# A change to a kernel

A Trainium2 kernel in Tile for eight cores. Each change is traced through the code before it is run; then its result is given, and at the end why.

## The inputs

From the reference program:

~~~python
kernel_name = 'mk_decoder_preln_d1_seqx_r4_f9f6ab'
~~~

The reference program's inputs, by name, type and shape, before any split over the cores:

~~~text
x: bfloat16 [8, 256, 256]
ctx_1024: bfloat16 [8, 256, 256]
L0_attn_Wq: bfloat16 [256, 256]
L0_attn_bq: bfloat16 [256]
L0_attn_Wk: bfloat16 [256, 256]
L0_attn_bk: bfloat16 [256]
L0_attn_Wv: bfloat16 [256, 256]
L0_attn_bv: bfloat16 [256]
L0_attn_Wo: bfloat16 [256, 256]
L0_attn_bo: bfloat16 [256]
L0_xattn_Wq: bfloat16 [256, 256]
L0_xattn_Wk: bfloat16 [256, 256]
L0_xattn_Wv: bfloat16 [256, 256]
L0_xattn_Wfc: bfloat16 [256, 256]
L0_ffn_gamma: bfloat16 [256]
L0_ffn_beta: bfloat16 [256]
L0_ffn_Wg: bfloat16 [8, 256]
L0_ffn_W1: bfloat16 [8, 256, 1024]
L0_ffn_b1: bfloat16 [8, 1024]
L0_ffn_W2: bfloat16 [8, 1024, 256]
L0_ffn_b2: bfloat16 [8, 256]
~~~

## The kernel

This version passes the check below.

~~~python
import numpy as np
import ml_dtypes
from concourse import bass, mybir
from concourse.libnrt import TRN2_NUM_CORES_PER_NODE as NODE
from concourse.libnrt import PhysicalAddress, get_dma_mask_from_physical, logical_to_physical_core_id
from concourse.kernels.custom_comms.operand import DstId, remote_transfer
F32 = mybir.dt.float32
BF = mybir.dt.bfloat16
I32 = mybir.dt.int32
U32 = mybir.dt.uint32
AF = mybir.ActivationFunctionType
OP = mybir.AluOpType
AX = mybir.AxisListType
ET = mybir.EngineType
P = 128
EPS = 1e-5
W = 256
def input_shard_spec():
    ax = ("core_a", "core_b", "hbm")
    return {"x": (ax, None, None), "ctx_1024": (ax, None, None)}
def kernel(tc, ins, outs):
    nc = tc.nc
    with (
        tc.sbuf_pool(name="sb", bufs=1) as sb,
        tc.sbuf_pool(name="rot", bufs=4) as rot,
        tc.psum_pool(name="ps", bufs=6) as ps,
    ):
        body(tc, nc, ins, outs[0], sb, rot, ps)
def body(tc, nc, ins, out, sb, rot, ps):
    V, S, G, T, SY = nc.vector, nc.scalar, nc.gpsimd, nc.tensor, nc.sync
    g = lambda n: ins["L0_" + n]
    cb_ = np.zeros((P, 392), np.float32)
    cb_[:, 0:128] = np.eye(128)
    cb_[:, 128:256] = np.kron(np.eye(8), np.ones((16, 16)))
    cb_[:, 256:264] = np.kron(np.eye(8), np.ones((16, 1)))
    cb_[:, 264:392] = np.triu(np.ones((128, 128)), 1)
    cdram = nc.inline_tensor(cb_.astype(ml_dtypes.bfloat16), name="consts_bf")
    iodram = nc.inline_tensor(np.tile(np.arange(1, W + 1), (P, 1)).astype(ml_dtypes.bfloat16), name="consts_io")
    def bank(dt=F32, shape=None):
        return ps.tile(shape or [P, 512], dt, name="bank", tag="bank")
    def ld(eng, name, shape, src, dt=BF):
        t = sb.tile(shape, dt, name=name)
        eng.dma_start(out=t[:], in_=src)
        return t
    nat = lambda ap: ap.rearrange("(t p) d -> p t d", p=P)
    row = lambda ap: ap.rearrange("(o d) -> o d", o=1)
    S.preload_act_table_set("natural_log_exp_and_others")
    pid = nc.partition_id()
    with tc.manual_schedule():
        def ldT(name, src):
            t = sb.tile([P, 2, 256], BF, name=name)
            SY.dma_start_transpose(out=t[:], in_=src)
            return t
        xs = ld(SY, "xs", [P, 2, 256], nat(ins["x"][0, :, :]))
        cst = ld(S, "cst", [P, 392], cdram[:, :])
        ident, ltri = cst[:, 0:128], cst[:, 264:392]
        wk_n = ld(SY, "wk_n", [P, 2, 256], nat(g("attn_Wk")[:, :]))
        wv_n = ld(SY, "wv_n", [P, 2, 256], nat(g("attn_Wv")[:, :]))
        wq_n = ld(SY, "wq_n", [P, 2, 256], nat(g("attn_Wq")[:, :]))
        cx = ld(SY, "cx", [P, 2, 256], nat(ins["ctx_1024"][0, :, :]))
        wkv = sb.tile([P, 2, 2, 256], BF, name="wkv")
        SY.dma_start(out=wkv[:, :, 0, :], in_=nat(g("xattn_Wk")[:, :]))
        SY.dma_start(out=wkv[:, :, 1, :], in_=nat(g("xattn_Wv")[:, :]))
        wo_n = ld(SY, "wo_n", [P, 2, 256], nat(g("attn_Wo")[:, :]))
        woT = ldT("woT", g("attn_Wo")[:, :])
        qm = sb.tile([P, 2, 2, 256], BF, name="qm")
        SY.dma_start(out=qm[:, :, 0, :], in_=nat(g("xattn_Wq")[:, :]))
        wfc = sb.tile([P, 2, 264], BF, name="wfc")
        SY.dma_start(out=wfc[:, :, 0:256], in_=nat(g("xattn_Wfc")[:, :]))
        wxT = ldT("wxT", g("xattn_Wq")[:, :])
        wfT = ldT("wfT", g("xattn_Wfc")[:, :])
        iota = ld(SY, "iota", [P, W], iodram[:, :])
        ones = sb.tile([P, 512], BF, name="ones")
        V.memset(ones[:], 1.0)
        brow = sb.tile([P, 4, 256], BF, name="brow")
        V.memset(brow[:], 0.0)
        vin = sb.tile([P, 256], BF, name="vin")
        V.memset(vin[:], 0.0)
        b2n = sb.tile([P, 256], BF, name="b2n")
        V.memset(b2n[:], 0.0)
        b1t = sb.tile([P, 8, P], BF, name="b1t")
        V.memset(b1t[:], 0.0)
        def brow_ld(i, n):
            G.dma_start(out=brow[0:1, i, :], in_=row(g(n)[:]))
        brow_ld(0, "attn_bk")
        brow_ld(2, "attn_bv")
        brow_ld(1, "attn_bq")
        w1 = [sb.tile([P, 2, 1024], BF, name=f"w1_{e}") for e in range(8)]
        w2 = [sb.tile([P, 8, 256], BF, name=f"w2_{e}") for e in range(8)]
        b7 = sb.tile([P, 256], BF, name="b7")
        for e in range(8):
            if e == 5:
                SY.dma_start(out=b7[:], in_=g("ffn_b2")[7:8, :].to_broadcast([P, 256]))
            SY.dma_start(out=w1[e][:], in_=g("ffn_W1")[e, :, :].rearrange("(k p) f -> p k f", p=P))
            SY.dma_start(out=w2[e][:], in_=g("ffn_W2")[e, :, :].rearrange("(k p) d -> p k d", p=P))
        onef = sb.tile([P, P], F32, name="onef")
        V.memset(onef[:], 1.0)
        boc = sb.tile([P, 256], BF, name="boc")
        ye = [sb.tile([P, 2, W], BF, name=f"ye{i}") for i in range(2)]
        yT = sb.tile([P, 2, 512 + W], BF, name="yT")
        hh = [sb.tile([P, 8, W], BF, name=f"hh{i}") for i in range(2)]
        y7 = sb.tile([P, 2, 256], BF, name="y7")
        every = sb.tile([P, 8, 512], BF, name="every")
        fsel = sb.tile([P, 8, W], BF, name="fsel")
        V.memset(boc[:], 0.0)
        def warm(n):
            pw = bank()
            for _ in range(n):
                T.matmul(pw[:], ones[:, 0:P], ones[:], start=True, stop=True)
        def T2(name, w=256, dt=BF):
            return sb.tile([P, 2, w], dt, name=name)
        mhalf = sb.tile([P, 2], F32, name="mhalf")
        G.memset(mhalf[:], -0.5)
        def cb(name, val):
            t = sb.tile([P, 1], F32, name=name)
            V.memset(t[:], float(val))
            return t[:]
        LN16 = float(0.5 * np.log(65536.0))
        c_eps, c_eps10, c_den = cb("c_eps", EPS), cb("c_eps10", 1e-10 / 1.00001), cb("c_den", 1e-6)
        def rsq(dst, src, bias, tag):
            l = rot.tile(list(src.shape), F32, name="l", tag="rsq" + tag)
            S.activation(l[:], src, AF.Ln, bias=bias)
            S.activation(dst, l[:], AF.Exp, scale=-0.5)
        def transp(src):
            pt = bank(BF, [P, 2, 256])
            for t in range(2):
                for k in range(2):
                    T.transpose(pt[:, k, t * P:(t + 1) * P], src[:, t, k * P:(k + 1) * P], ident)
            return pt
        warm(7)
        mv = sb.tile([P, 2, 2], F32, name="mv")
        rstd = sb.tile([P, 2], F32, name="rstd")
        h, xc = T2("h"), T2("xc")
        hT = sb.tile([P, 2, 2, P], BF, name="hT")
        wkT = T2("wkT")
        sts = []
        for t in range(2):
            st = rot.tile([P, 6], F32, name="st")
            V.bn_stats(st[:], xs[:, t, :])
            sts.append(st)
        for t in range(2):
            V.bn_aggr(mv[:, t, :], sts[t][:])
        rsq(rstd[:], mv[:, :, 1], c_eps, "a")
        brow_ld(3, "attn_bo")
        G.dma_start(out=vin[0:8, :], in_=g("ffn_Wg")[:, :])
        G.dma_start(out=vin[8:9, :], in_=row(g("ffn_gamma")[:]))
        G.dma_start(out=vin[9:10, :], in_=row(g("ffn_beta")[:]))
        G.dma_start(out=b2n[0:8, :], in_=g("ffn_b2")[:, :])
        G.dma_start(out=b1t[0:8, :, :], in_=g("ffn_b1")[:, :].rearrange("e (k f) -> k e f", f=P))
        G.memset(yT[:], 0.0)
        G.memset(y7[:], 0.0)
        for t in range(2):
            V.tensor_scalar(xc[:, t, :], xs[:, t, :], mv[:, t, 0:1], None, OP.subtract)
        wqT, wvT, cT = T2("wqT"), T2("wvT"), T2("cT")
        pt = transp(wk_n)
        S.copy(wkT[:], pt[:])
        pt = transp(wv_n)
        S.copy(wvT[:], pt[:])
        for t in range(2):
            V.tensor_scalar(h[:, t, :], xc[:, t, :], rstd[:, t:t + 1], None, OP.mult)
        for t in range(2):
            ph_ = bank(BF, [P, 2, P])
            for k in range(2):
                T.transpose(ph_[:, k, :], h[:, t, k * P:(k + 1) * P], ident)
            (V.tensor_copy if t == 0 else S.copy)(hT[:, t, :, :], ph_[:])
        pt = transp(wq_n)
        V.tensor_copy(wqT[:], pt[:])
        small = ps.tile([P, 256], F32, name="small", tag="small", bufs=1)
        o1 = ones[:, 0:P]
        kr, ke, vs, qr, qe = T2("kr"), T2("ke"), T2("vs"), T2("qr"), T2("qe")
        m_ = sb.tile([P, 256], F32, name="phi_m")
        r_ = sb.tile([P, 256], F32, name="phi_r")
        rq = T2("phi_q", dt=F32)
        pk = []
        for t in range(2):
            pk.append(bank())
            for k in range(2):
                T.matmul(pk[t][:, 0:256], hT[:, t, k, :], wkT[:, k, :], start=(k == 0), stop=False)
            T.matmul(pk[t][:, 0:256], o1, brow[:, 0, :], start=False, stop=True)
        ptc = transp(cx)
        pv = [bank(F32, [P, 256]) for _ in range(2)]
        for t in range(2):
            for k in range(2):
                T.matmul(pv[t][:], hT[:, t, k, :], wvT[:, k, :], start=(k == 0), stop=False)
            T.matmul(pv[t][:], o1, brow[:, 2, :], start=False, stop=True)
        for k in range(2):
            for c in range(2):
                T.matmul(small[:, k:k + 1], wo_n[:, c, k * P:(k + 1) * P], ones[:, 0:1], start=(c == 0), stop=(c == 1))
        pq = [bank(F32, [P, 256]) for _ in range(2)]
        for m in range(2):
            for k in range(2):
                T.matmul(pq[m][:], wqT[:, k, m * P:(m + 1) * P], hT[:, :, k, :], start=(k == 0), stop=False)
            T.matmul(pq[m][:], brow[:, 1, m * P:(m + 1) * P], ones[:, 0:256], start=False, stop=True)
        for k in range(2):
            T.matmul(small[:, 16 + k * 10:26 + k * 10], vin[:, k * P:(k + 1) * P], ident[:, 0:10], start=True, stop=True)
        wom = sb.tile([P, 2], F32, name="wom")
        cols = sb.tile([P, 2, 10], F32, name="cols")
        V.tensor_scalar(m_[:], pk[0][:, 0:256], 0.0, None, OP.min)
        S.activation(r_[:], pk[1][:, 0:256], AF.Relu, scale=-1.0)
        V.tensor_scalar(kr[:, 0, :], pk[0][:, 0:256], 0.0, None, OP.max)
        S.activation(ke[:, 0, :], m_[:], AF.Exp)
        S.activation(ke[:, 1, :], r_[:], AF.Exp, scale=-1.0)
        V.tensor_scalar(kr[:, 1, :], pk[1][:, 0:256], 0.0, None, OP.max)
        V.tensor_copy(vs[:, 0, :], pv[0][:])
        S.copy(vs[:, 1, :], pv[1][:])
        V.tensor_copy(cT[:], ptc[:])
        bom = sb.tile([1, 1], F32, name="bom")
        junkb = sb.tile([1, 256], F32, name="junkb")
        V.scalar_tensor_tensor(junkb[:], brow[0:1, 3, :], 1.0 / 256, ones[0:1, 0:256], OP.mult, OP.mult, accum_out=bom[:])
        for m in range(2):
            S.activation(rq[:, m, :], pq[m][:], AF.Relu, scale=-1.0)
        for m in range(2):
            S.activation(qe[:, m, :], rq[:, m, :], AF.Exp, scale=-1.0)
        V.tensor_scalar(wom[:], small[:, 0:2], 1.0 / 256, None, OP.mult)
        V.tensor_scalar(qr[:, 0, :], pq[0][:], 0.0, None, OP.max)
        V.tensor_scalar(boc[0:1, :], brow[0:1, 3, :], bom[:], None, OP.subtract)
        S.activation(qr[:, 1, :], pq[1][:], AF.Relu)
        kvm = sb.tile([P, 2, 2, P], BF, name="kvm")
        pz = bank(F32, [P, 512])
        kparts = [(x, t) for t in range(2) for x in (kr, ke)]
        for m in range(2):
            mm = slice(m * P, (m + 1) * P)
            for i, (x, t) in enumerate(kparts):
                T.matmul(pz[:, 256 + m:257 + m], x[:, t, mm], ones[:, 0:1], start=(i == 0), stop=(i == 3))
            for i, (x, t) in enumerate(kparts):
                T.matmul(pz[:, mm], x[:, t, mm], vs[:, t, mm], start=(i == 0), stop=(i == 3))
        pc = [bank() for _ in range(2)]
        for t in range(2):
            for k in range(2):
                T.matmul(pc[t][:], cT[:, k, t * P:(t + 1) * P], wkv[:, k, :, :].rearrange("p a b -> p (a b)"), start=(k == 0), stop=(k == 1))
        mask = cst[:, 128:256]
        zs = sb.tile([P, 2], F32, name="zs")
        V.tensor_copy(zs[:], pz[:, 256:258])
        for m in range(2):
            V.tensor_tensor(kvm[:, m, 0, :], pz[:, m * P:(m + 1) * P], mask, OP.mult)
            V.tensor_scalar(kvm[:, m, 1, :], mask, zs[:, m:m + 1], None, OP.mult)
        wocT = T2("wocT")
        for k in range(2):
            G.tensor_scalar(wocT[:, k, :], woT[:, k, :], wom[:, k:k + 1], None, OP.subtract)
        nk = sb.tile([P, 2], F32, name="nk")
        nkm = sb.tile([P, 2], F32, name="nkm")
        rk = sb.tile([P, 2], BF, name="rk")
        for t in range(2):
            junk = rot.tile([P, 256], F32, name="junk")
            S.activation(junk[:], pc[t][:, 0:256], AF.Square, accum_out=nk[:, t:t + 1])
        vvs = []
        for t in range(2):
            vv = rot.tile([P, 256], F32, name="vv")
            V.tensor_copy(vv[:], pc[t][:, 256:512])
            vvs.append(vv)
        V.tensor_scalar(nkm[:], nk[:], 1e-24, None, OP.max)
        V.tensor_copy(cols[:], small[:, 16:36].rearrange("p (k e) -> p k e", k=2))
        G.tensor_tensor(rk[:], nkm[:], mhalf[:], OP.pow)
        pns = []
        for m in range(2):
            pn = bank(F32, [P, 2, 256])
            for j in (1, 0):
                for x in (qe, qr):
                    T.matmul(pn[:, j, :], kvm[:, m, j, :], x[:, m, :], start=(x is qe), stop=(x is qr))
            pns.append(pn)
        oT = T2("oT")
        den, rd = T2("den", dt=F32), T2("rd", dt=F32)
        for m in range(2):
            S.activation(den[:, m, :], pns[m][:, 1, :], AF.Ln, bias=c_den)
        for m in range(2):
            S.activation(rd[:, m, :], den[:, m, :], AF.Exp, scale=-1.0)
        prod = T2("prod")
        V.tensor_tensor(prod[:, 0, :], pc[0][:, 0:256], vvs[0][:], OP.mult)
        V.tensor_tensor(prod[:, 1, :], pc[1][:, 0:256], vvs[1][:], OP.mult)
        gam = sb.tile([P, 2], F32, name="gam")
        gb = sb.tile([P, 2, 16], F32, name="gb")
        G.tensor_scalar(gam[:], cols[:, :, 8], float(1.00001 ** -0.5), None, OP.mult)
        bet = cols[:, :, 9]
        for k in range(2):
            G.tensor_scalar(gb[:, k, 0:8], cols[:, k, 0:8], gam[:, k:k + 1], None, OP.mult)
            G.tensor_scalar(gb[:, k, 8:16], cols[:, k, 0:8], cols[:, k, 9:10], None, OP.mult)
        G.tensor_copy(fsel[:], ident[:, 0:8].unsqueeze(2).to_broadcast([P, 8, W]))
        G.memset(hh[1][:], 0.0)
        for y in ye:
            G.memset(y[:], 0.0)
        pa = ps.tile([P, 2, 256], F32, name="pa", tag="acc", bufs=1)
        for t in range(2):
            T.matmul(pa[:, t, :], ident, xs[:, t, :], start=(t == 0), stop=False, skip_group_check=True)
            T.matmul(pa[:, t, :], ident, cx[:, t, :], start=False, stop=False, skip_group_check=True)
            T.matmul(pa[:, t, :], o1, brow[:, 3, :], start=False, stop=False, skip_group_check=True)
        xT, xsq = T2("x1cT"), T2("xsq")
        pxs = []
        for c in range(2):
            px = bank()
            for t in range(2):
                T.matmul(px[:, t * P:(t + 1) * P], xc[:, t, c * P:(c + 1) * P], ident, start=(t == 0), stop=False, skip_group_check=True)
            pxs.append(px)
        for m in range(2):
            for t in range(2):
                T.matmul(small[:, 96 + m:97 + m], prod[:, t, m * P:(m + 1) * P], rk[:, t:t + 1], start=(t == 0), stop=(t == 1))
        for c in range(2):
            T.matmul(pxs[c][:, 0:256], boc[:, c * P:(c + 1) * P], ones[:, 0:256], start=False, stop=False, skip_group_check=True)
        V.tensor_tensor(oT[:, 0, :], pns[0][:, 0, :], rd[:, 0, :], OP.mult)
        kvc = sb.tile([P, 2], F32, name="kvc")
        V.tensor_copy(kvc[:], small[:, 96:98])
        wxqT = T2("wxqT")
        for m in range(2):
            V.tensor_scalar(wxqT[:, m, :], wxT[:, m, :], kvc[:, m:m + 1], None, OP.mult)
        V.tensor_tensor(oT[:, 1, :], pns[1][:, 0, :], rd[:, 1, :], OP.mult)
        for k in range(2):
            T.matmul(small[:, 48:64], onef[:], gb[:, k, :], start=(k == 0), stop=(k == 1))
        for k in range(2):
            T.matmul(small[:, 208 + k * 8:216 + k * 8], b2n[:, k * P:(k + 1) * P], ident[:, 0:8], start=True, stop=True)
        pms = []
        for c in range(2):
            pm_ = bank()
            for m in range(2):
                T.matmul(pm_[:, 0:256], wxqT[:, m, c * P:(c + 1) * P], wfc[:, m, 0:256], start=(m == 0), stop=(m == 1))
            pms.append(pm_)
        for m in range(2):
            for c in range(2):
                T.matmul(pxs[c][:, 0:256], wocT[:, m, c * P:(c + 1) * P], oT[:, m, :], start=False, stop=(m == 1), skip_group_check=True)
        V.tensor_copy(xT[:, 0, :], pxs[0][:, 0:256])
        S.copy(xT[:, 1, :], pxs[1][:, 0:256])
        V.tensor_copy(qm[:, 0, 1, :], pms[0][:, 0:256])
        S.copy(qm[:, 1, 1, :], pms[1][:, 0:256])
        for c in range(2):
            V.tensor_tensor(xsq[:, c, :], xT[:, c, :], xT[:, c, :], OP.mult)
        gsb = sb.tile([P, 16], F32, name="gsb")
        cbias = gsb[:, 8:16]
        x2 = T2("x2", dt=F32)
        z = T2("z")
        mv2 = sb.tile([P, 2, 2], F32, name="mv2")
        nq = sb.tile([P, 2], F32, name="nq")
        rn = sb.tile([P, 2], F32, name="rn")
        s2 = sb.tile([P, 2], F32, name="s2")
        s3 = sb.tile([P, 2], F32, name="s3")
        lg = T2("lg", 8, F32)
        r0 = T2("r0", 8, F32)
        poq, pom = bank(F32, [P, 2, 256]), bank(F32, [P, 2, 256])
        for t in range(2):
            for c in range(2):
                T.matmul(poq[:, t, :], xT[:, c, t * P:(t + 1) * P], qm[:, c, 0, :], start=(c == 0), stop=(c == 1))
        for u in range(2):
            for c in range(2):
                T.matmul(small[:, 104 + u:105 + u], xsq[:, c, u * P:(u + 1) * P], ones[:, 0:1], start=(c == 0), stop=(c == 1))
        for t in range(2):
            for m in range(2):
                T.matmul(pa[:, t, :], oT[:, m, t * P:(t + 1) * P], woT[:, m, :], start=False, stop=(m == 1), skip_group_check=True)
        for t in range(2):
            for c in range(2):
                T.matmul(pom[:, t, :], xT[:, c, t * P:(t + 1) * P], qm[:, c, 1, :], start=(c == 0), stop=(c == 1))
        y1 = T2("y1", dt=F32)
        gcen = sb.tile([P, 2, 8], F32, name="gcen")
        gT = sb.tile([P, 2, 2, 8], BF, name="gT")
        ve1 = sb.tile([P, 2], F32, name="ve1")
        iv1 = sb.tile([P, 2], F32, name="iv1")
        lb1 = sb.tile([P, 2], F32, name="lb1")
        V.tensor_scalar(ve1[:], small[:, 104:106], 1.0 / 256, EPS, OP.mult, OP.add)
        V.reciprocal(iv1[:], ve1[:])
        V.tensor_copy(gsb[:], small[:, 48:64])
        for k in range(2):
            V.scalar_tensor_tensor(gcen[:, k, :], gsb[:, 0:8], -1.0 / 256, gb[:, k, 0:8], OP.mult, OP.add)
        V.tensor_copy(gT[:, 0, :, :], gcen[:])
        V.tensor_tensor(gT[:, 1, :, :], gcen[:], gT[:, 0, :, :], OP.subtract)
        for t in range(2):
            junk = rot.tile([P, 256], F32, name="junk")
            S.activation(junk[:], poq[:, t, :], AF.Square, accum_out=nq[:, t:t + 1])
            V.tensor_scalar(nq[:, t:t + 1], nq[:, t:t + 1], iv1[:, t:t + 1], 1e-24, OP.mult, OP.max)
        S.activation(lb1[:], ve1[:], AF.Ln)
        V.tensor_scalar(lb1[:], lb1[:], -0.5, LN16, OP.mult, OP.add)
        for t in range(2):
            S.activation(rn[:, t:t + 1], nq[:, t:t + 1], AF.Ln, scale=65536.0)
        for t in range(2):
            S.activation(rn[:, t:t + 1], rn[:, t:t + 1], AF.Exp, scale=-0.5, bias=lb1[:, t:t + 1])
        S.copy(y1[:], pa[:])
        for m in range(2):
            for j in range(2):
                for k in range(2):
                    T.matmul(small[:, 64 + m * 8:72 + m * 8], wfT[:, k, m * P:(m + 1) * P], gT[:, j, k, :], start=(j + k == 0), stop=(j + k == 2))
        V.tensor_copy(wfc[:, :, 256:264], small[:, 64:80].rearrange("p (m e) -> p m e", m=2))
        warm(2)
        mg = sb.tile([P, 2, 8], BF, name="mg")
        pmg = small[:, 224:240].rearrange("p (c e) -> p c e", c=2)
        for c in range(2):
            for m in range(2):
                T.matmul(pmg[:, c, :], wxqT[:, m, c * P:(c + 1) * P], wfc[:, m, 256:264], start=(m == 0), stop=(m == 1))
        V.tensor_copy(mg[:], pmg)
        warm(2)
        pr = small[:, 112:144].rearrange("p (t e) -> p t e", t=2)
        for t in range(2):
            tt = slice(t * P, (t + 1) * P)
            for j in range(2):
                for k in range(2):
                    T.matmul(pr[:, t, 0:8], cT[:, k, tt], gT[:, j, k, :], start=(j + k == 0), stop=False)
            for j in range(2):
                for k in range(2):
                    T.matmul(pr[:, t, 0:8], xT[:, k, tt], gT[:, j, k, :], start=False, stop=(j + k == 2))
            for k in range(2):
                T.matmul(pr[:, t, 8:16], xT[:, k, tt], mg[:, k, :], start=(k == 0), stop=(k == 1))
        warm(12)
        sts = [rot.tile([P, 6], F32, name="st") for _ in range(2)]
        for t in range(2):
            V.scalar_tensor_tensor(x2[:, t, :], pom[:, t, :], rn[:, t:t + 1], y1[:, t, :], OP.mult, OP.add)
        for t in range(2):
            V.bn_stats(sts[t][:], x2[:, t, :])
        V.tensor_copy(r0[:], pr[:, :, 0:8])
        for t in range(2):
            V.bn_aggr(mv2[:, t, :], sts[t][:])
        rsq(s2[:], mv2[:, :, 1], c_eps10, "b")
        for t in range(2):
            V.scalar_tensor_tensor(r0[:, t, :], pr[:, t, 8:16], rn[:, t:t + 1], r0[:, t, :], OP.mult, OP.add)
        nms = sb.tile([P, 2], F32, name="nms")
        V.scalar_tensor_tensor(nms[:], mv2[:, :, 0], -1.0, s2[:], OP.mult, OP.mult)
        S.activation(z[:, 0, :], x2[:, 0, :], AF.Identity, scale=s2[:, 0:1], bias=nms[:, 0:1])
        S.preload_act_table_set("gelu_apprx_tanh_and_others")
        G.tensor_scalar(z[:, 1, :], x2[:, 1, :], s2[:, 1:2], nms[:, 1:2], OP.mult, OP.add)
        a3 = sb.tile([P, 2], F32, name="a3")
        c3 = sb.tile([P, 2], F32, name="c3")
        G.tensor_scalar(a3[:], mv2[:, :, 1], EPS, None, OP.add)
        G.tensor_tensor(s3[:], a3[:], mhalf[:], OP.pow)
        G.tensor_scalar(a3[:], s3[:], 1.0, None, OP.add)
        G.tensor_tensor(c3[:], s3[:], mv2[:, :, 0], OP.mult)
        G.tensor_scalar(c3[:], c3[:], -1.0, None, OP.mult)
        mx = T2("mx", 8, F32)
        ix = T2("ix", 8, U32)
        io8 = sb.tile([P, 8], F32, name="io8")
        V.tensor_scalar(io8[:], iota[:, 0:8], -1.0, None, OP.add)
        for t in range(2):
            V.scalar_tensor_tensor(lg[:, t, :], r0[:, t, :], s2[:, t:t + 1], cbias, OP.mult, OP.add)
        for t in range(2):
            V.max(mx[:, t, :], lg[:, t, :])
        for t in range(2):
            V.max_index(ix[:, t, :], mx[:, t, :], lg[:, t, :])
        io8b = io8[:].unsqueeze(1).to_broadcast([P, 2, 8])
        oh = sb.tile([P, 2, 2, 8], F32, name="oh")
        for j in range(2):
            V.tensor_tensor(oh[:, j, :, :], io8b, ix[:, :, j:j + 1].to_broadcast([P, 2, 8]), OP.is_equal)
        cs = T2("cs", 24)
        sel = cs[:, :, 16:24]
        V.tensor_tensor(sel, oh[:, 0, :, :], oh[:, 1, :, :], OP.add)
        pp = small[:, 160:208]
        T.matmul(pp[:, 0:8], ltri, sel[:, 0, :], start=True, stop=True)
        T.matmul(pp[:, 8:16], ltri, sel[:, 1, :], start=True, stop=False)
        T.matmul(pp[:, 8:16], ones[:, 0:P], sel[:, 0, :], start=False, stop=True)
        for t in range(2):
            T.matmul(pp[:, 16:24], ones[:, 0:P], sel[:, t, :], start=(t == 0), stop=(t == 1))
        pos = T2("pos", 8, F32)
        ci = sb.tile([1, 8], I32, name="ci")
        ci2 = sb.tile([1, 8], I32, name="ci2")
        V.tensor_scalar(ci[0:1, 0:8], pp[0:1, 16:24], 1.0, None, OP.max)
        V.scalar_tensor_tensor(pos[:], pp[:, 0:16].rearrange("p (t e) -> p t e", t=2), 1.0, sel, OP.add, OP.mult)
        warm(3)
        WHY = "sums of 0/1 selections of this core's 256 tokens"
        engs = {"pe": (T, ET.PE), "act": (S, ET.Activation), "dve": (V, ET.DVE)}
        r1, r2, rB = {}, {}, {}
        def load_counts(key):
            eng, et = engs[key]
            k1, kw, k2 = eng.to_reg(1), eng.to_reg(W), eng.to_reg(2)
            _, cnt = nc.values_load_multi_w_load_instructions(ci[0:1, :], engines=[et], min_val=1, max_val=256, skip_runtime_bounds_check_because=WHY)
            for e in range(8):
                r1[key, e], r2[key, e] = eng.shape_register(e), eng.shape_register(8 + e)
            u = [(k1, k1)] * 3
            def move(*es):
                eng.move_shape(
                    [r[key, e] for e in es for r in (r1, r2)],
                    [s for e in es for s in ([(k1, cnt[e])] + u, [(k1, cnt[e]), (kw, k2)] + u[:2])],
                )
            def rest():
                for e in (1, 3, 5):
                    move(e, e + 1)
                move(7)
                if key != "act":
                    rB[key] = eng.shape_register(16)
                    eng.move_shape([rB[key]], [[(k1, (cnt[7] + 127) // 128 * 255 - 254)] + u])
            move(0)
            return rest
        def d1(ap, key, e):
            return ap.shape_from_register(r1[key, e])
        def d2(ap, key, e):
            return ap.shape_from_register(r2[key, e])
        acc = [None, None]
        def onehot(e, eng):
            pm_ = rot.tile([P, 2, W], BF, name="pm", bufs=6)
            for t in range(2):
                eng.tensor_scalar(pm_[:, t, :], iota[:], pos[:, t, e:e + 1], None, OP.is_equal)
            return pm_
        def gather_mm(e, pm_):
            px = [bank(F32, [P, W]) for _ in range(2)]
            for k in range(2):
                for t in range(2):
                    T.matmul(d1(px[k][:], "pe", e), z[:, t, k * P:(k + 1) * P], d1(pm_[:, t, :], "pe", e), start=(t == 0), stop=(t == 1))
            return px
        def gather_ev(e, px):
            xg = rot.tile([P, 2, W], BF, name="xg", bufs=2)
            V.tensor_scalar(d1(xg[:, 0, :], "dve", e), d1(px[0][:], "dve", e), gam[:, 0:1], bet[:, 0:1], OP.mult, OP.add)
            S.activation(d1(xg[:, 1, :], "act", e), d1(px[1][:], "act", e), AF.Identity, scale=gam[:, 1:2], bias=bet[:, 1:2])
            return xg
        def l1(e, xg, b):
            ph = bank(F32, [P, 2, W])
            T.matmul(d2(ph[:], "pe", e), b1t[:, e, :], d2(fsel[:, 2 * b:2 * b + 2, :], "pe", e), start=True, stop=False, skip_group_check=True)
            for j in range(2):
                f = 2 * b + j
                for k in range(2):
                    T.matmul(d1(ph[:, j, :], "pe", e), w1[e][:, k, f * P:(f + 1) * P], d1(xg[:, k, :], "pe", e), start=False, stop=(k == 1), skip_group_check=True)
            S.activation(d2(hh[e % 2][:, 2 * b:2 * b + 2, :], "act", e), d2(ph[:], "act", e), AF.Gelu_apprx_tanh)
        def l2(e, py, d):
            for f in range(8):
                T.matmul(d1(py[:, d, :], "pe", e), w2[e][:, f, d * P:(d + 1) * P], d1(hh[e % 2][:, f, :], "pe", e), start=(f == 0), stop=(f == 7))
        def y_ev(e, py, d):
            S.activation(d1(ye[e % 2][:, d, :], "act", e), d1(py[:, d, :], "act", e), AF.Identity, bias=b2c[:, d, e:e + 1])
        def place(e):
            V.tensor_copy(yT[:, :, bass.ds(off[e], W)], ye[e % 2][:])
        ys = sb.tile([P, 4, 256], BF, name="ys")
        GT = sb.tile([P, 6, 2, P], BF, name="GT")
        ex = T2("ex", 8, F32)
        ssum = sb.tile([P, 2], F32, name="ssum")
        dn = sb.tile([P, 2], F32, name="dn")
        gt = sb.tile([P, 2, 2], F32, name="gt")
        g7 = sb.tile([P, 2], F32, name="g7")
        posc = sb.tile([P, 2, 2, 2], F32, name="posc")
        pw = [T2(f"pw{i}", W) for i in range(3)]
        res = T2("res", dt=F32)
        b2c = T2("b2c", 8, F32)
        def prefix():
            V.tensor_tensor_scan(cs[:, 0, 1:9], ones[:, 0:8], cs[:, 0, 16:24], 0.0, OP.mult, OP.add)
            V.tensor_tensor_scan(cs[:, 1, 1:9], ones[:, 0:8], cs[:, 1, 16:24], 0.0, OP.mult, OP.add)
        th = T2("th", 8, F32)
        def softmax_a():
            V.tensor_tensor(th[:], mx[:], mx[:, :, 0:1].to_broadcast([P, 2, 8]), OP.subtract)
        def softmax_b():
            V.tensor_scalar(ex[:], th[:], -1.0, 1.0, OP.mult, OP.add)
            V.reciprocal(ex[:], ex[:])
            V.scalar_tensor_tensor(ex[:], th[:], 1.0, ex[:], OP.add, OP.mult)
            V.tensor_reduce(ssum[:], ex[:], AX.X, OP.add)
        def gates_a():
            offs = sb.tile([P, 8], F32, name="offs")
            pq2 = T2("pq2", 8, F32)
            pr2 = sb.tile([P, 2, 2, 7], F32, name="pr2")
            V.scalar_tensor_tensor(dn[:], ssum[:], 1e-9, ex[:, :, 1], OP.mult, OP.add)
            V.tensor_copy(offs[:], pp[:, 24:32])
            V.tensor_scalar(dn[:], dn[:], 1.0, None, OP.add)
            V.tensor_tensor(pq2[:], pos[:], offs[:].unsqueeze(1).to_broadcast([P, 2, 8]), OP.add)
            V.reciprocal(gt[:, 0, :], dn[:])
            for j in range(2):
                V.tensor_tensor(pr2[:, j, :, :], pq2[:, :, 0:7], oh[:, j, :, 0:7], OP.mult)
            V.tensor_tensor(gt[:, 1, :], gt[:, 0, :], ex[:, :, 1], OP.mult)
            V.tensor_reduce(posc[:, 0, :, :], pr2[:], AX.X, OP.add)
            V.tensor_scalar(posc[:, 1, :, :], posc[:, 0, :, :], -256.0, None, OP.add)
        def gates_b():
            g8 = sb.tile([P, 2], F32, name="g8")
            V.tensor_tensor(g7[:], oh[:, 0, :, 7], gt[:, 0, :], OP.mult)
            V.tensor_tensor(g8[:], oh[:, 1, :, 7], gt[:, 1, :], OP.mult)
            V.tensor_tensor(g7[:], g7[:], g8[:], OP.add)
        def scat(i, t):
            if True:
                tmp = rot.tile([P, 2, W], BF, name="ptmp", bufs=4)
                for j in range(2):
                    V.tensor_scalar(tmp[:, j, :], iota[:], posc[:, i, j, t:t + 1], gt[:, j, t:t + 1], OP.is_equal, OP.mult)
                G.tensor_tensor(pw[i][:, t, :], tmp[:, 0, :], tmp[:, 1, :], OP.add)
        def scat_last():
            for t in range(2):
                V.tensor_scalar(pw[2][:, t, :], iota[:], pos[:, t, 7:8], g7[:, t:t + 1], OP.is_equal, OP.mult)
        def scat_t(i):
            pt = bank(BF, [P, 2, 2, P])
            for j in range(2):
                for t in range(2):
                    T.transpose(pt[:, j, t, :], pw[i][:, t, j * P:(j + 1) * P], ident)
            S.copy(GT[:, 2 * i:2 * i + 2, :, :], pt[:])
        def back(i):
            pt = bank(BF, [P, 2, 256])
            for j in range(2):
                for d in range(2):
                    T.transpose(pt[:, j, d * P:(d + 1) * P], yT[:, d, (2 * i + j) * P:(2 * i + j + 1) * P], ident)
            V.tensor_copy(ys[:, 2 * i:2 * i + 2, :], pt[:])
        def accum(t, j, src, start=False, stop=False):
            T.matmul(acc[t][:], GT[:, j, t, :], src, start=start, stop=stop, skip_group_check=True)
        V.memset(cs[:, :, 0:1], 0.0)
        pm = [None] * 8
        pm[0] = onehot(0, V)
        rest = load_counts("pe")
        px = gather_mm(0, pm[0])
        warm(1)
        rest()
        rest = load_counts("dve")
        rest_a = load_counts("act")
        xg = gather_ev(0, px)
        rest()
        rest_a()
        pm[1] = onehot(1, V)
        for e in range(4, 8):
            pm[e] = onehot(e, G)
        G.memset(every[:, 0, 0:16], 0.0)
        for e in range(8):
            l1(e, xg, 0)
            l1(e, xg, 1)
            if e < 7:
                px = gather_mm(e + 1, pm[e + 1])
                xgn = gather_ev(e + 1, px)
            if e == 0:
                V.tensor_copy(b2c[:], small[:, 208:224].rearrange("p (k e) -> p k e", k=2))
                prefix()
                softmax_a()
                pm[2] = onehot(2, V)
            if e == 2:
                gates_a()
            if e in (3, 5):
                for t in range(2):
                    scat(e // 2 - 1, t)
            if e == 3:
                for t in range(2):
                    G.tensor_scalar(res[:, t, :], x2[:, t, :], a3[:, t:t + 1], c3[:, t:t + 1], OP.mult, OP.add)
            if e == 4:
                gates_b()
                scat_last()
            if e > 0:
                py = bank(F32, [P, 2, W])
                l2(e - 1, py, 0)
            if e < 7:
                l1(e, xg, 2)
            if e == 1:
                for t in range(2):
                    T.matmul(pp[:, 24:32], ones[:, 0:P], cs[:, t, 0:8], start=(t == 0), stop=(t == 1))
                V.tensor_copy(ci2[0:1, :], pp[0:1, 24:32])
                _, off = nc.values_load_multi_w_load_instructions(ci2[0:1, :], engines=[ET.DVE], min_val=0, max_val=512, skip_runtime_bounds_check_because=WHY)
                pm[3] = onehot(3, V)
            if e > 0:
                l2(e - 1, py, 1)
                for d in range(2):
                    y_ev(e - 1, py, d)
                place(e - 1)
            if e == 7:
                l1(e, xg, 2)
            l1(e, xg, 3)
            if e == 0:
                S.activation(th[:], th[:], AF.Tanh, scale=0.5)
            if e == 1:
                softmax_b()
            if e == 5:
                scat_t(0)
            if e == 6:
                scat_t(2)
            if e == 7:
                scat_t(1)
            xg = xgn
        pd = [bank(F32, [P, P]) for _ in range(2)]
        def l2_last(fs):
            for f in fs:
                for d in range(2):
                    T.matmul(pd[d][:], hh[1][:, f, 0:P], w2[7][:, f, d * P:(d + 1) * P], start=(f == 0), stop=(f == 7))
        dB = lambda ap, key: ap.shape_from_register(rB[key])
        l2_last(range(4))
        back(0)
        back(1)
        l2_last((4, 5))
        pe_ = bank(F32, [P, 256])
        T.matmul(dB(pe_[:], "pe"), fsel[:, 7, 0:P], dB(b2n[:], "pe"), start=True, stop=False)
        for f in range(8):
            T.matmul(dB(pe_[:], "pe"), hh[1][:, f, P:2 * P], dB(w2[7][:, f, :], "pe"), start=False, stop=(f == 7))
        l2_last((6, 7))
        for t in range(2):
            acc[t] = ps.tile([P, 256], F32, name="acc", tag=("acc", "small")[t], bufs=1)
        V.tensor_copy(dB(y7[:, 1, :], "dve"), dB(pe_[:], "dve"))
        for d in range(2):
            V.tensor_tensor(y7[:, 0, d * P:(d + 1) * P], pd[d][:], b7[:, d * P:(d + 1) * P], OP.add)
        fin = T2("fin")
        for t in range(2):
            for j in range(4):
                accum(t, j, ys[:, j, :], start=(j == 0))
            T.matmul(dB(acc[t][:], "pe"), GT[:, 5, t, :], dB(y7[:, 1, :], "pe"), start=False, stop=False, skip_group_check=True)
            accum(t, 4, y7[:, 0, :], stop=True)
            V.tensor_tensor(fin[:, t, :], acc[t][:], res[:, t, :], OP.add)
    with tc.collective(replica_groups=[list(range(8))], shared_outs=[every[:]], sems=7) as cc:
        send_to_rank0(tc, cc, every, fin)
    store = lambda eng, b, src: eng.dma_start(out=out[b, :, :].rearrange("(t p) d -> p t d", p=P), in_=src)
    with tc.If(pid == 0):
        store(SY, 0, fin[:])
        for b in (1, 2, 4, 6, 7, 3, 5):
            store(SY if b in (1, 6, 3) else S, b, every[:, b, :].rearrange("p (t d) -> p t d", t=2))
def send_to_rank0(tc, cc, every, fin):
    phys = lambda lg, slot: logical_to_physical_core_id(lg, slot, trn_type="TRN2")
    alike = all(phys(k, 0) == phys(k, 1) for k in range(NODE))
    for arm in tc.SwitchCoreId([ET.Pool], n=NODE if alike else 4 * NODE):
        slot = 0 if alike else arm.node_id_4 & 1
        lg = arm.logical % NODE
        rank = lg % 8
        first = lg - rank
        mask = lambda r: get_dma_mask_from_physical(phys(first + r, slot), phys(first, slot))
        if rank == 0:
            cc.wait_entry_barrier(synchronizes=[every[:]])
            for r in range(1, 8):
                cc.wait_inc(cc.sems[r - 1], bin(mask(r)).count("1"), acquire=[every[:, r, :]])
        else:
            to = PhysicalAddress.from_phys(phys(first, slot))
            cc.remote_dma_fused([
                remote_transfer(
                    dst_ids=[DstId(rid=to.rid, pnc=to.pnc)],
                    dma_engine_mask=mask(rank),
                    remote_sem=cc.sems[rank - 1].sem,
                    src=fin[:].rearrange("p t d -> p (t d)"),
                    dst=every[:, rank, :],
                )
            ])
~~~

## The check

Each version is built for the chip and then run in the instruction-level simulator with its race detector on. The run must end, and the outputs must be finite and agree with the reference within bounds. A version can fail by a data race, a semaphore race, a deadlock, NaN or inf, wrong values, a read of memory that it has not written, or a refusal by the build. The simulator fills memory that was never written with NaN and refuses most reads of bytes that still belong to an earlier tile. Tile gives a tile its slot at its first write; tiles of one tag take their slots in the order in which the code first writes them, while other ready work may be reordered; a deadlock over slots is found when the kernel is built.

## Change 1, to the kernel above

~~~diff
--- before.py
+++ after.py
@@ -95,14 +95,12 @@
             SY.dma_start(out=w2[e][:], in_=g("ffn_W2")[e, :, :].rearrange("(k p) d -> p k d", p=P))
         onef = sb.tile([P, P], F32, name="onef")
         V.memset(onef[:], 1.0)
-        boc = sb.tile([P, 256], BF, name="boc")
         ye = [sb.tile([P, 2, W], BF, name=f"ye{i}") for i in range(2)]
         yT = sb.tile([P, 2, 512 + W], BF, name="yT")
         hh = [sb.tile([P, 8, W], BF, name=f"hh{i}") for i in range(2)]
         y7 = sb.tile([P, 2, 256], BF, name="y7")
         every = sb.tile([P, 8, 512], BF, name="every")
         fsel = sb.tile([P, 8, W], BF, name="fsel")
-        V.memset(boc[:], 0.0)
         def warm(n):
             pw = bank()
             for _ in range(n):
@@ -127,7 +125,7 @@
                 for k in range(2):
                     T.transpose(pt[:, k, t * P:(t + 1) * P], src[:, t, k * P:(k + 1) * P], ident)
             return pt
-        warm(7)
+        warm(6)
         mv = sb.tile([P, 2, 2], F32, name="mv")
         rstd = sb.tile([P, 2], F32, name="rstd")
         h, xc = T2("h"), T2("xc")
@@ -154,8 +152,7 @@
         wqT, wvT, cT = T2("wqT"), T2("wvT"), T2("cT")
         pt = transp(wk_n)
         S.copy(wkT[:], pt[:])
-        pt = transp(wv_n)
-        S.copy(wvT[:], pt[:])
+        ptv = transp(wv_n)
         for t in range(2):
             V.tensor_scalar(h[:, t, :], xc[:, t, :], rstd[:, t:t + 1], None, OP.mult)
         for t in range(2):
@@ -163,6 +160,7 @@
             for k in range(2):
                 T.transpose(ph_[:, k, :], h[:, t, k * P:(k + 1) * P], ident)
             (V.tensor_copy if t == 0 else S.copy)(hT[:, t, :, :], ph_[:])
+        S.copy(wvT[:], ptv[:])
         pt = transp(wq_n)
         V.tensor_copy(wqT[:], pt[:])
         small = ps.tile([P, 256], F32, name="small", tag="small", bufs=1)
@@ -193,7 +191,9 @@
             T.matmul(pq[m][:], brow[:, 1, m * P:(m + 1) * P], ones[:, 0:256], start=False, stop=True)
         for k in range(2):
             T.matmul(small[:, 16 + k * 10:26 + k * 10], vin[:, k * P:(k + 1) * P], ident[:, 0:10], start=True, stop=True)
+            T.matmul(small[:, 36 + k:37 + k], brow[:, 3, k * P:(k + 1) * P], ident[:, 0:1], start=True, stop=True)
         wom = sb.tile([P, 2], F32, name="wom")
+        boc, bocc = sb.tile([P, 2], F32, name="boc"), sb.tile([P, 2], F32, name="bocc")
         cols = sb.tile([P, 2, 10], F32, name="cols")
         V.tensor_scalar(m_[:], pk[0][:, 0:256], 0.0, None, OP.min)
         S.activation(r_[:], pk[1][:, 0:256], AF.Relu, scale=-1.0)
@@ -204,16 +204,13 @@
         V.tensor_copy(vs[:, 0, :], pv[0][:])
         S.copy(vs[:, 1, :], pv[1][:])
         V.tensor_copy(cT[:], ptc[:])
-        bom = sb.tile([1, 1], F32, name="bom")
-        junkb = sb.tile([1, 256], F32, name="junkb")
-        V.scalar_tensor_tensor(junkb[:], brow[0:1, 3, :], 1.0 / 256, ones[0:1, 0:256], OP.mult, OP.mult, accum_out=bom[:])
         for m in range(2):
             S.activation(rq[:, m, :], pq[m][:], AF.Relu, scale=-1.0)
         for m in range(2):
             S.activation(qe[:, m, :], rq[:, m, :], AF.Exp, scale=-1.0)
         V.tensor_scalar(wom[:], small[:, 0:2], 1.0 / 256, None, OP.mult)
+        V.tensor_copy(boc[:], small[:, 36:38])
         V.tensor_scalar(qr[:, 0, :], pq[0][:], 0.0, None, OP.max)
-        V.tensor_scalar(boc[0:1, :], brow[0:1, 3, :], bom[:], None, OP.subtract)
         S.activation(qr[:, 1, :], pq[1][:], AF.Relu)
         kvm = sb.tile([P, 2, 2, P], BF, name="kvm")
         pz = bank(F32, [P, 512])
@@ -228,6 +225,8 @@
         for t in range(2):
             for k in range(2):
                 T.matmul(pc[t][:], cT[:, k, t * P:(t + 1) * P], wkv[:, k, :, :].rearrange("p a b -> p (a b)"), start=(k == 0), stop=(k == 1))
+        for k in range(2):
+            T.matmul(small[:, 40:41], onef[:], boc[:, k:k + 1], start=(k == 0), stop=(k == 1))
         mask = cst[:, 128:256]
         zs = sb.tile([P, 2], F32, name="zs")
         V.tensor_copy(zs[:], pz[:, 256:258])
@@ -249,6 +248,7 @@
             V.tensor_copy(vv[:], pc[t][:, 256:512])
             vvs.append(vv)
         V.tensor_scalar(nkm[:], nk[:], 1e-24, None, OP.max)
+        V.scalar_tensor_tensor(bocc[:], small[:, 40:41].to_broadcast([P, 2]), -1.0 / 256, boc[:], OP.mult, OP.add)
         V.tensor_copy(cols[:], small[:, 16:36].rearrange("p (k e) -> p k e", k=2))
         G.tensor_tensor(rk[:], nkm[:], mhalf[:], OP.pow)
         pns = []
@@ -293,32 +293,18 @@
         for m in range(2):
             for t in range(2):
                 T.matmul(small[:, 96 + m:97 + m], prod[:, t, m * P:(m + 1) * P], rk[:, t:t + 1], start=(t == 0), stop=(t == 1))
-        for c in range(2):
-            T.matmul(pxs[c][:, 0:256], boc[:, c * P:(c + 1) * P], ones[:, 0:256], start=False, stop=False, skip_group_check=True)
         V.tensor_tensor(oT[:, 0, :], pns[0][:, 0, :], rd[:, 0, :], OP.mult)
+        V.tensor_tensor(oT[:, 1, :], pns[1][:, 0, :], rd[:, 1, :], OP.mult)
         kvc = sb.tile([P, 2], F32, name="kvc")
         V.tensor_copy(kvc[:], small[:, 96:98])
         wxqT = T2("wxqT")
         for m in range(2):
             V.tensor_scalar(wxqT[:, m, :], wxT[:, m, :], kvc[:, m:m + 1], None, OP.mult)
-        V.tensor_tensor(oT[:, 1, :], pns[1][:, 0, :], rd[:, 1, :], OP.mult)
-        for k in range(2):
-            T.matmul(small[:, 48:64], onef[:], gb[:, k, :], start=(k == 0), stop=(k == 1))
-        for k in range(2):
-            T.matmul(small[:, 208 + k * 8:216 + k * 8], b2n[:, k * P:(k + 1) * P], ident[:, 0:8], start=True, stop=True)
-        pms = []
-        for c in range(2):
-            pm_ = bank()
-            for m in range(2):
-                T.matmul(pm_[:, 0:256], wxqT[:, m, c * P:(c + 1) * P], wfc[:, m, 0:256], start=(m == 0), stop=(m == 1))
-            pms.append(pm_)
         for m in range(2):
             for c in range(2):
                 T.matmul(pxs[c][:, 0:256], wocT[:, m, c * P:(c + 1) * P], oT[:, m, :], start=False, stop=(m == 1), skip_group_check=True)
-        V.tensor_copy(xT[:, 0, :], pxs[0][:, 0:256])
-        S.copy(xT[:, 1, :], pxs[1][:, 0:256])
-        V.tensor_copy(qm[:, 0, 1, :], pms[0][:, 0:256])
-        S.copy(qm[:, 1, 1, :], pms[1][:, 0:256])
+        V.tensor_scalar(xT[:, 0, :], pxs[0][:, 0:256], bocc[:, 0:1], None, OP.add)
+        S.activation(xT[:, 1, :], pxs[1][:, 0:256], AF.Identity, bias=bocc[:, 1:2])
         for c in range(2):
             V.tensor_tensor(xsq[:, c, :], xT[:, c, :], xT[:, c, :], OP.mult)
         gsb = sb.tile([P, 16], F32, name="gsb")
@@ -339,9 +325,20 @@
         for u in range(2):
             for c in range(2):
                 T.matmul(small[:, 104 + u:105 + u], xsq[:, c, u * P:(u + 1) * P], ones[:, 0:1], start=(c == 0), stop=(c == 1))
+        pms = []
+        for c in range(2):
+            pm_ = bank()
+            for m in range(2):
+                T.matmul(pm_[:, 0:256], wxqT[:, m, c * P:(c + 1) * P], wfc[:, m, 0:256], start=(m == 0), stop=(m == 1))
+            pms.append(pm_)
+        V.tensor_copy(qm[:, 0, 1, :], pms[0][:, 0:256])
         for t in range(2):
             for m in range(2):
                 T.matmul(pa[:, t, :], oT[:, m, t * P:(t + 1) * P], woT[:, m, :], start=False, stop=(m == 1), skip_group_check=True)
+        for k in range(2):
+            T.matmul(small[:, 48:64], onef[:], gb[:, k, :], start=(k == 0), stop=(k == 1))
+        for k in range(2):
+            T.matmul(small[:, 208 + k * 8:216 + k * 8], b2n[:, k * P:(k + 1) * P], ident[:, 0:8], start=True, stop=True)
         for t in range(2):
             for c in range(2):
                 T.matmul(pom[:, t, :], xT[:, c, t * P:(t + 1) * P], qm[:, c, 1, :], start=(c == 0), stop=(c == 1))
@@ -362,6 +359,7 @@
             junk = rot.tile([P, 256], F32, name="junk")
             S.activation(junk[:], poq[:, t, :], AF.Square, accum_out=nq[:, t:t + 1])
             V.tensor_scalar(nq[:, t:t + 1], nq[:, t:t + 1], iv1[:, t:t + 1], 1e-24, OP.mult, OP.max)
+        S.copy(qm[:, 1, 1, :], pms[1][:, 0:256])
         S.activation(lb1[:], ve1[:], AF.Ln)
         V.tensor_scalar(lb1[:], lb1[:], -0.5, LN16, OP.mult, OP.add)
         for t in range(2):
~~~

### Trace

**Step 1. The hunks in order.**
- 1: drops the bf16 `boc` row tile and its memset.
- 2: `warm(7)` becomes `warm(6)`.
- 3 and 4: the `wv_n` transpose is held as `ptv`; its `S.copy` to `wvT` moves behind the two `hT` copies (tag `bank`).
- 5: two matmuls into `small[:, 36:38]`; new fp32 tiles `boc`, `bocc`, each [P, 2].
- 6: `bom`, `junkb` and the two vector ops that made the old `boc` go; `V.tensor_copy(boc[:], small[:, 36:38])` enters.
- 7: a two-matmul group into `small[:, 40:41]`.
- 8: `bocc` is computed from `small[:, 40:41]` and `boc`.
- 9: the `boc` matmuls into `pxs` go; `oT[:, 1]` moves up; the `small[:, 48:64]`, `small[:, 208:224]` and `pms` blocks and both `qm[:, c, 1, :]` copies leave; the `xT` evacuations add `bocc`.
- 10: `pms`, the copy to `qm[:, 0, 1, :]` and the two `small` blocks return, before the `pom` matmuls.
- 11: `S.copy(qm[:, 1, 1, :], pms[1][:, 0:256])` returns, after the `Square` loop.

**Step 2. `warm(6)` and `ptv`.** Does holding `ptv` longer starve the six `bank` slots? First writes run: warm 1, `wk_n` 2, `ptv` 3, two `ph_` 4 and 5, `wq_n` 6, `pk` 7 and 8, `ptc` 9. Tile 3 is released by `S.copy(wvT[:], ptv[:])`. That copy waits on the scalar queue behind the `hT` copy of t=1, which needs only `ph_` number 5, already written ahead of tile 9. No cycle. `wvT` is still written before the `pv` matmuls in the code. Closed.

**Step 3. New columns of `small`.** Do 36, 37 and 40 collide with others? `cols` uses 16:26 and 26:36; the next block starts at 48. They are free. Does a `start=True` break an open group in that bank? The Trainium skill's PSUM page says a first matmul clears the written bits over the whole bank, not the data. The matmuls at 16, 36, 26 and 37 are each one-matmul groups. The pair at 40 is issued back to back, k=0 start and k=1 add, with no other write to `small` between. The groups at 104, 48 and 208 likewise run uninterrupted in `small`. Closed.

**Step 4. Values of `boc` and `bocc`.** `brow[:, 3, k*P:(k+1)*P]` is the stationary operand and `ident[:, 0:1]` selects partition 0. Result on partition m: `bo[k*128+m]`. `brow` was zeroed and row 0 of index 3 filled by `brow_ld(3, "attn_bo")`, earlier in the code. With `onef` (fp32, all ones) the pair at column 40 sums all 256 biases on every partition. Then `bocc` = `boc` − sum/256, the centred bias in transposed layout. The vector op has one PSUM input (`small`), its other tensor is in SBUF, and the output is in SBUF, so the limit of one PSUM tensor input holds. Values are the former ones, without the bf16 rounding.

**Step 5. `pxs` without the bias matmuls.** For c=0: t=0 starts the bank and writes 0:128; t=1 without start finds clear bits at 128:256 and overwrites. The `wocT` matmuls then add over 0:256, and m=1 stops. The bias enters as a per-partition scalar in `V.tensor_scalar(xT[:, 0, :], ... bocc[:, 0:1]` and as `bias=bocc[:, 1:2]` in the `Identity` activation. `bocc` is written well before. Sound.

**Step 6. Slots after the move.** Tiles: `pz` 14, `pc` 15 and 16, `pn` 17 and 18, `pxs` 19 and 20. New first-write order: `poq` 21, `pms[0]` 22, `pms[1]` 23, `pom` 24. Tile 21 takes the slot of `pc[0]`, whose last reader is `prod`; 22 that of `pc[1]`; 23 waits for `pn` 17, read last by `oT[:, 0]`; 24 for `pn` 18, read last by `oT[:, 1]`. Every one of those readers precedes in the code. The next `warm(2)` takes a `pxs` slot, free after the `xT` evacuations. No cycle found in slots.

**Step 7. Who writes `qm[:, :, 1, :]` before `pom` reads it?** The reader:
`T.matmul(pom[:, t, :], xT[:, c, t * P:(t + 1) * P], qm[:, c, 1, :], start=(c == 0), stop=(c == 1))`.
Trips: (t=0, c=0) reads `qm[:, 0, 1, :]`; (0, 1) reads `qm[:, 1, 1, :]`; (1, 0) and (1, 1) repeat those.
For c=0, `V.tensor_copy(qm[:, 0, 1, :], pms[0][:, 0:256])` stands above the `pom` loop in hunk 10.
For c=1, the sole writer is `S.copy(qm[:, 1, 1, :], pms[1][:, 0:256])`. Hunk 11 puts it after the `Square` loop, which follows `y1`, `gcen`, `ve1` and `gT`, all of which stand below the `pom` loop. The write is therefore later in the code than the read.

**Step 8. Can dependency tracking put the copy first?** Tile derives order from the access history in traced order. At the c=1 matmul the history holds no write to those bytes, so there is no read-after-write wait; the later copy sees an earlier reader and gets a write-after-read wait instead. The copy is held until the matmul has read. The wrong order is thus enforced rather than left to chance.

**Step 9. Could something else have filled those bytes?** `qm` is `[P, 2, 2, 256]` with one DMA: `SY.dma_start(out=qm[:, :, 0, :], ...)`, index 0 of the third dimension only. No memset of `qm` exists. The pool has `bufs=1` and the tile its own name, so no other tile under this name fills it. `qm[:, 1, 1, :]` is never written before the read, on all eight cores.

**Step 10. Consequence.** The fill is NaN. The (0, 1) matmul multiplies 128 rows of NaN into `pom[:, 0, :]`, and (1, 1) does the same to `pom[:, 1, :]`. From there `x2`, its statistics, `z` and the outputs would all be NaN, if the run got that far.

**Step 11. Weighing.** The slot moves, the new `small` columns and the bias algebra hold. The fault in steps 7 to 9 is certain on every schedule: a matmul operand half of which has no writer yet. It is met at the read itself, before any NaN reaches an output, so a read of unwritten memory ranks first and NaN as its consequence second. No race is expected, since the later copy is ordered behind the read. The forecast is a failure by reading `qm[:, 1, 1, :]` before it was written.

Verdict before the run: it reads memory that it has not written, or goes out of bounds (chance of passing: 3 in 100).

### Result

The version read memory that it had not written, or went out of bounds.

~~~text
concourse.bass_interp.WorkerFailure: Worker process crashed during simulation: 1 (exit code 1), 2 (exit code 1), 3 (exit code 1), 4 (exit code 1), 5 (exit code 1), 6 (exit code 1), 7 (exit code 1), 8 (exit code 1)
Worker 1 raised RuntimeError: Attempt to read data for sbuf tensor qm_132 (id: 15) accessed memory that's uninitialized
(The other workers' errors are in this exception's `raised`, and on stderr.)
~~~

## Trying a fix

Steps 7 to 9 found this fault: worker 1's `qm_132` is the tile `qm`, and the uninitialized bytes are `qm[:, 1, 1, :]`. The `pom` loop must stand below their writer. Moving that loop, rather than the copy, keeps the copy behind the `Square` loop, as the change wants.

~~~diff
--- before.py
+++ after.py
@@ -340,7 +340,4 @@
         for k in range(2):
             T.matmul(small[:, 208 + k * 8:216 + k * 8], b2n[:, k * P:(k + 1) * P], ident[:, 0:8], start=True, stop=True)
-        for t in range(2):
-            for c in range(2):
-                T.matmul(pom[:, t, :], xT[:, c, t * P:(t + 1) * P], qm[:, c, 1, :], start=(c == 0), stop=(c == 1))
         y1 = T2("y1", dt=F32)
         gcen = sb.tile([P, 2, 8], F32, name="gcen")
@@ -361,4 +358,7 @@
             V.tensor_scalar(nq[:, t:t + 1], nq[:, t:t + 1], iv1[:, t:t + 1], 1e-24, OP.mult, OP.max)
         S.copy(qm[:, 1, 1, :], pms[1][:, 0:256])
+        for t in range(2):
+            for c in range(2):
+                T.matmul(pom[:, t, :], xT[:, c, t * P:(t + 1) * P], qm[:, c, 1, :], start=(c == 0), stop=(c == 1))
         S.activation(lb1[:], ve1[:], AF.Ln)
         V.tensor_scalar(lb1[:], lb1[:], -0.5, LN16, OP.mult, OP.add)
~~~

Both halves of `qm[:, :, 1, :]` now have a traced writer before the read. No TensorE instruction stands between the loop's old and new places, so TensorE order and the first writes of tag `bank` stay the same. The copy waits for `pms[1]` and follows the `Square` loop, which needs only `poq`: no cycle. What remains is a fault that the failed read hid, such as a value error in the new bias path, and that seems unlikely. Chance of passing: 93 in 100.

The patched version passed the check.

The run confirms that both halves of `qm[:, :, 1, :]` are now written before the `pom` loop reads them and that the outputs agree; the patched version was not run on a chip. The patch cures the fault and gives up no part of the change. Moving the copy above the loop would also mend it, but would lose its place behind `Square`. The forecast's "needs only `poq`" is false of the whole loop: its vector lines also read `iv1`.

## Why change 1 failed

The rule comes from the code together with the way Tile tracks dependencies: a read waits only for writes traced before it; a later write waits for the read instead.

Before the change, both copies into the second half of `qm` stood ahead of the `pom` loop.

A chip would be harmed too (not run): the second term of `pom` would multiply whatever SBUF happened to hold.

The trace in hindsight. The forecast was right, for the right cause. Step 7 decided it by finding the sole writer below its reader; step 9 closed the other possible writers, and step 8 ruled out the scheduler rescuing the order. The count of `bank` tiles in step 6 recomputes: `pz` is 14, `poq` 21, `pom` 24. Step 5's bank clearing and step 4's column sum also hold. The result settles that the read is caught before any NaN reaches an output, which step 11 forecast. The patched version keeps the new `small` columns and the bias terms and passes, which supports steps 3 to 5 in the simulator only.

To carry over. When a change moves a write or a read of a tile, find for each part of the tile that is read the first read in code order, and check that the write whose value it needs stands above it; under Tile a later write is ordered behind the read, never ahead of it.
